# A change to a kernel

A Trainium2 kernel in raw Bass. Each change is traced through the code before it is run; then its result is given, and at the end why.

## The kernel

This version passes the check below. Parts that the changes do not touch are left out, as marked.

~~~python
from contextlib import ExitStack
import numpy as np
import concourse.bass as bass
from concourse import mybir
F32 = mybir.dt.float32
F32R = mybir.dt.float32r
F16 = mybir.dt.float16
BF16 = mybir.dt.bfloat16
I32 = mybir.dt.int32
ALU = mybir.AluOpType
ACT = mybir.ActivationFunctionType
P = 128
N = 384
F = 1024
H = 16
D = F // H
NT = N // P
KT = F // P
PAIRS = H // 2
E = 6528
ET = E // P
EG = 4
GROUPS = -(-ET // EG)
DST_ROW = 64
NW = 3 + 3 + 1
SLABS = NW * KT
HALF = 512
GS = F // HALF
KS = KT // GS
RAW = 3
RING = 4
AHEAD = RING - 1
HOTS = 2 * EG
EPS = 1e-5
LOW = -3.0e38
SCALE = 1.0 / float(np.sqrt(D))
EXP0 = 24
assert SCALE == 0.125 and H * D == F and ET * P == E and EXP0 + 4 * ET < 254
V0, VV0, Q0, K0, QK0, O0 = 0, KT, 2 * KT, 3 * KT, 4 * KT, 6 * KT
BQ, BK, BV, BIQ, BIK, BIV = (n * KT for n in range(6))
UNITS_FIRST = 2
UNITS_OF_SLAB = [2, 1, 1, 2, 1, 1, 2, 1]
assert UNITS_FIRST + sum(UNITS_OF_SLAB) == GROUPS
def tiles_of(group):
    return range(group * EG, min((group + 1) * EG, ET))
def gat_kernel(nc, slabs, x, edge_cols, edge_rows, edge_weights, biases, bo, out):
    with ExitStack() as ctx:
        def sb(name, shape, dt):
            return ctx.enter_context(nc.sbuf_tensor(name, shape, dt))
        def sem(name):
            return ctx.enter_context(nc.semaphore(name))
        x_sb = sb("x_sb", [P, NT, F], F32)
        a_hi = sb("a_hi", [P, KT, N], F32R)
        a_lo = sb("a_lo", [P, KT, N], F32R)
        b_hi = sb("b_hi", [P, KT, N], F32R)
        b_lo = sb("b_lo", [P, KT, N], F32R)
        c_hi = sb("c_hi", [P, KT, N], F32R)
        c_lo = sb("c_lo", [P, KT, N], F32R)
        v2 = sb("v2", [P, NT, PAIRS, 4, D], F32R)
        raw = sb("raw", [P, RAW, F], F32)
        w_hi = sb("w_hi", [P, RING, F], F32R)
        w_lo = sb("w_lo", [P, RING, F], F32R)
        qk_hi = sb("qk_hi", [P, 2, 2, N], F32R)
        qk_lo = sb("qk_lo", [P, 2, 2, N], F32R)
        work = sb("work", [P, NT * N + N], F32)
        prob = sb("prob", [P, 2, NT, N], F32)
        pt_hi = sb("pt_hi", [P, NT, N], F32R)
        pt_lo = sb("pt_lo", [P, NT, N], F32R)
        head_out = sb("head_out", [P, N], F32)
        bo_sb = sb("bo_sb", [P, F], F32)
        bias = sb("bias", [P, 6 * KT], F32)
        cols_i = sb("cols_i", [P, 3, ET], I32)
        cols = sb("cols", [P, 2, ET], F32)
        rows_i = sb("rows_i", [P, P], I32)
# ... lines 75 to 81 left out
        type3 = sb("type3", [P, ET], I32)
        cls_e = sb("cls_e", [P, ET], I32)
        tile_expo = sb("tile_expo", [P, ET], F32)
        hot_dst = sb("hot_dst", [P, HOTS, N], BF16)
        iota = sb("iota", [P, N], F16)
        select = sb("select", [P, ET], F16)
        above = sb("above", [P, P], F16)
        ident = sb("ident", [P, P], F32)
        ew = sb("ew", [P, 4], F32)
        sp = sb("sp", [P, 5, 4], F32)
        stats = sb("stats", [P, NT, 2, 6], F32)
        mean_var = sb("mean_var", [P, NT, 2], F32)
        var_eps = sb("var_eps", [P, NT], F32)
        minus_half = sb("minus_half", [P, NT], F32)
        rstd = sb("rstd", [P, NT], F32)
        shift = sb("shift", [P, NT], F32)
        row_max = sb("row_max", [P, 2, NT], F32)
        neg_max = sb("neg_max", [P, 2, NT], F32)
        row_sum = sb("row_sum", [P, 2, NT], F32)
        row_inv = sb("row_inv", [P, 2, NT], F32)
        y = x_sb
        assert HOTS * N * 2 == (NT + 1) * N * 4
        hot_src = work[:, :].bitcast(BF16).rearrange("p (r n) -> p r n", n=N)
        mask = work[:, 0:NT * N].rearrange("p (t n) -> p t n", n=N)
        half_sum = work[:, NT * N:(NT + 1) * N]
        diag = prob[:, 0]
        pick = prob
        winner = x_sb[:, 0:2, :].rearrange("p a b -> p (a b)")[:, 0:NT * N].rearrange("p (t n) -> p t n", n=N)
        cls = x_sb[:, 1:3, :].rearrange("p a b -> p (a b)")[:, 2 * F - NT * N:].bitcast(I32).rearrange("p (t n) -> p t n", n=N)
        bank = [ctx.enter_context(nc.psum_tensor(f"bank{i}", [P, HALF], F32)) for i in range(8)]
        mask_bank = bank[0:3]
        key_bank = bank[6:8]
        h_bank = bank[3:6]
        tile_bank = bank[3:5]
        v2_bank = [bank[5:8], bank[0:3]]
        score_bank = bank[0:3]
        pt_bank = bank[5:8]
        pair_bank = bank[3]
        head_bank = bank[4]
        out_bank = [bank[0:3], bank[5:8]]
        edges_in, small_in, bo_in, y_in = sem("edges_in"), sem("small_in"), sem("bo_in"), sem("y_in")
        x_in = [sem(f"x_in{t}") for t in range(NT)]
        slab_in = [sem(f"slab_in{r}") for r in range(RAW)]
        const_step, iota_ok, select_ok, above_ok = sem("const_step"), sem("iota_ok"), sem("select_ok"), sem("above_ok")
# ... lines 126 to 130 left out
        sp_step, sp_in, sp_exp, sp_ln, sp_ok = sem("sp_step"), sem("sp_in"), sem("sp_exp"), sem("sp_ln"), sem("sp_ok")
        mask_step, mask_ok = sem("mask_step"), sem("mask_ok")
        stats_step, stats_agg, var_ok, rstd_ok, shift_ok, h_ok = (
            sem("stats_step"), sem("stats_agg"), sem("var_ok"), sem("rstd_ok"), sem("shift_ok"), sem("h_ok"))
        h_turned, h_hi, h_lo = sem("h_turned"), sem("h_hi"), sem("h_lo")
        slab_hi, slab_lo, slab_used = sem("slab_hi"), sem("slab_lo"), sem("slab_used")
        tile_hi, tile_lo = sem("tile_hi"), sem("tile_lo")
        v2_done, v2_hi, v2_lo = sem("v2_done"), sem("v2_hi"), sem("v2_lo")
        score_done, masked, neg_max_ok = sem("score_done"), sem("masked"), sem("neg_max_ok")
        exp_done, inv_ok, prob_ok = sem("exp_done"), sem("inv_ok"), sem("prob_ok")
        pt_done, pt_hi_ok, pt_lo_ok = sem("pt_done"), sem("pt_hi_ok"), sem("pt_lo_ok")
        head_done, half_ok, head_sum, head_hi, head_lo = (
            sem("head_done"), sem("half_ok"), sem("head_sum"), sem("head_hi"), sem("head_lo"))
        y_ok, out_done, out_ok, stored = sem("y_ok"), sem("out_done"), sem("out_ok"), sem("stored")
        block = ctx.enter_context(nc.Block())
        def tile_place(t):
            stage, j = t // KT, t % KT
            if stage < 3:
                hi, lo, b = [(b_hi, b_lo, BV), (b_hi, b_lo, BQ), (c_hi, c_lo, BK)][stage]
                return hi[:, j, :], lo[:, j, :], b + j, tile_bank[t % 2]
            pair, which = (t - 3 * KT) // 2, t % 2
            return (qk_hi[:, pair % 2, which, :], qk_lo[:, pair % 2, which, :],
                    (BIQ, BIK)[which] + pair, pair_bank)
        def slab_of(t):
            return t if t < KT else t + KT
        def rows_of(h):
            own = (h % 2) * D
            return slice(own, own + D), slice(D - own, 2 * D - own)
        @block.sync
        def _(sp_eng):
            for t in range(NT):
                sp_eng.dma_start(x_sb[:, t, :], x[t * P:(t + 1) * P, :]).then_inc(x_in[t], 16)
            for s in range(SLABS):
                if s >= RAW:
                    sp_eng.wait_ge(slab_hi, s - RAW + 1)
                    sp_eng.wait_ge(slab_lo, s - RAW + 1)
                sp_eng.dma_start(raw[:, s % RAW, :], slabs[s]).then_inc(slab_in[s % RAW], 16)
                if s == VV0 + RAW:
                    sp_eng.wait_ge(h_turned, KT)
                    sp_eng.wait_ge(mask_ok, 1)
                    for t in range(NT):
                        sp_eng.dma_start(y[:, t, :], x[t * P:(t + 1) * P, :]).then_inc(y_in, 16)
            for g in range(GS):
                for t in range(NT):
                    sp_eng.wait_ge(out_ok, g * NT + t + 1)
                    sp_eng.dma_start(out[t * P:(t + 1) * P, g * HALF:(g + 1) * HALF],
# ... lines 177 to 179 left out
        def _(pool):
# ... lines 181 to 200 left out
                nc.gpsimd.affine_select(out=diag[:, t, :], in_=diag[:, t, :], compare_op=ALU.not_equal,
                                        fill=2.0 ** (EXP0 - 1 - 127), base=t * P, pattern=[[-1, N]],
                                        channel_multiplier=1).then_inc(diag_ok, 1)
            pool.wait_ge(var_ok, 1)
            nc.gpsimd.tensor_tensor(rstd[:], var_eps[:], minus_half[:], ALU.pow).then_inc(rstd_ok, 1)
            def split_lo(s):
                pool.wait_ge(slab_hi, s + 1)
                if s >= RING:
                    pool.wait_ge(slab_used, s - RING + 1)
                nc.gpsimd.tensor_tensor(w_lo[:, s % RING, :], raw[:, s % RAW, :],
                                        w_hi[:, s % RING, :].bitcast(F32), ALU.subtract).then_inc(slab_lo, 1)
            def pair_lo_part(pair):
                pool.wait_ge(head_hi, pair + 1)
                nc.gpsimd.tensor_tensor(a_lo[:, pair, :], head_out[:], a_hi[:, pair, :].bitcast(F32),
                                        ALU.subtract).then_inc(head_lo, 1)
            for s in range(QK0 + 2 + AHEAD):
                split_lo(s)
                if s == Q0 + AHEAD:
                    pool.wait_ge(y_in, 16 * NT)
                    pool.wait_ge(bo_in, 16)
                    for t in range(NT):
                        nc.gpsimd.tensor_tensor(y[:, t, :], y[:, t, :], bo_sb[:], ALU.add).then_inc(y_ok, 1)
            for i in range(H + 1):
                s = QK0 + 2 + AHEAD + i
                if s < O0 + RING:
                    split_lo(s)
                if i >= 3 and i % 2 == 1:
                    pair_lo_part((i - 3) // 2)
                if i < H:
                    pool.wait_ge(inv_ok, i + 1)
                    for t in range(NT):
                        nc.gpsimd.tensor_scalar(prob[:, i % 2, t, :], prob[:, i % 2, t, :],
                                                row_inv[:, i % 2, t:t + 1], 1.0, ALU.mult,
                                                ALU.mult).then_inc(prob_ok, 1)
            pair_lo_part(PAIRS - 1)
            for s in range(O0 + RING, SLABS):
                split_lo(s)
        @block.scalar
        def _(act):
            act.dma_start(cols_i[:], edge_cols).then_inc(edges_in, 16)
            act.dma_start(rows_i[:], edge_rows).then_inc(edges_in, 16)
            act.dma_start(ew[:], edge_weights.rearrange("(a n) -> a n", a=1).to_broadcast([P, 4])).then_inc(small_in, 16)
            act.dma_start(bias[:], biases).then_inc(small_in, 16)
            act.dma_start(bo_sb[:], bo.rearrange("(a n) -> a n", a=1).to_broadcast([P, F])).then_inc(bo_in, 16)
            act.wait_ge(sp_in, 1)
            nc.scalar.activation(sp[:, 2, :], sp[:, 1, :], ACT.Exp).then_inc(sp_exp, 1)
            act.wait_ge(sp_exp, 1)
            nc.scalar.activation(sp[:, 3, :], sp[:, 2, :], ACT.Ln, bias=1.0).then_inc(sp_ln, 1)
            act.wait_ge(shift_ok, 1)
            for t in range(NT):
                nc.scalar.activation(x_sb[:, t, :], x_sb[:, t, :], ACT.Relu, scale=rstd[:, t:t + 1],
                                     bias=shift[:, t:t + 1]).then_inc(h_ok, 1)
            def split_hi(s):
                act.wait_ge(slab_in[s % RAW], 16 * (s // RAW + 1))
                if s >= RING:
                    act.wait_ge(slab_used, s - RING + 1)
                nc.scalar.activation(w_hi[:, s % RING, :], raw[:, s % RAW, :], ACT.Copy).then_inc(slab_hi, 1)
            def tile_hi_part(t):
                hi, _, b, psum = tile_place(t)
                act.wait_ge(slab_used, slab_of(t) + 1)
                nc.scalar.activation(hi, psum[:, 0:N], ACT.Identity, bias=bias[:, b:b + 1]).then_inc(tile_hi, 1)
            split_hi(0)
            for k in range(KT):
                act.wait_ge(h_turned, k + 1)
                nc.scalar.activation(a_hi[:, k, :], h_bank[k % 3][:, 0:N], ACT.Copy).then_inc(h_hi, 1)
            for s in range(1, AHEAD):
                split_hi(s)
            act.wait_ge(small_in, 32)
            for s in range(QK0 + 2):
                split_hi(s + AHEAD)
                if s < VV0:
                    tile_hi_part(s)
                elif s < Q0:
                    g, k = (s - VV0) // KS, (s - VV0) % KS
                    if k == KS - 1:
                        for t in range(NT):
# ... lines 277 to 286 left out
                    tile_hi_part(s - KT)
            def pair_hi_part(pair):
                act.wait_ge(head_sum, 2 * pair + 2)
                nc.scalar.activation(a_hi[:, pair, :], head_out[:], ACT.Copy).then_inc(head_hi, 1)
            for i in range(H + 1):
                if i >= 3 and i % 2 == 1:
                    pair_hi_part((i - 3) // 2)
# ... lines 294 to 300 left out
                        nc.scalar.activation(prob[:, i % 2, t, :], prob[:, i % 2, t, :], ACT.Exp, scale=SCALE,
                                             bias=neg_max[:, i % 2, t:t + 1],
                                             accum_out=row_sum[:, i % 2, t:t + 1]).then_inc(exp_done, 1)
                if QK0 + 2 + AHEAD + i < O0 + RING:
                    split_hi(QK0 + 2 + AHEAD + i)
                if i < 2 * PAIRS - 2:
                    tile_hi_part(3 * KT + 2 + i)
                if i >= 1:
                    own, other = rows_of(i - 1)
                    act.wait_ge(head_done, i)
                    b = BIV + (i - 1) // 2
                    nc.scalar.activation(half_sum[own, :], head_bank[other, 0:N], ACT.Identity,
                                         bias=bias[own, b:b + 1]).then_inc(half_ok, 1)
            pair_hi_part(PAIRS - 1)
            for s in range(O0 + RING, SLABS):
                split_hi(s)
        @block.vector
        def _(dve):
            dve.wait_ge(edges_in, 32)
# ... lines 320 to 326 left out
            dve.wait_ge(tile_expo_ok, 1)
            dve.wait_ge(edge_step, 4)
            nc.vector.tensor_tensor(expo[:], cls_e[:], tile_expo[:], ALU.add).then_inc(edge_step, 1)
            for t in range(NT):
                dve.wait_ge(x_in[t], 16)
                for b in range(2):
                    nc.vector.bn_stats(stats[:, t, b, :], x_sb[:, t, b * HALF:(b + 1) * HALF]).then_inc(stats_step, 1)
                dve.wait_ge(stats_step, 2 * (t + 1))
                nc.vector.bn_aggr(mean_var[:, t, :], stats[:, t, :, :]).then_inc(stats_agg, 1)
            dve.wait_ge(stats_agg, NT)
            nc.vector.tensor_scalar(var_eps[:], mean_var[:, :, 1], EPS, None, ALU.add).then_inc(var_ok, 1)
            dve.wait_ge(small_in, 32)
            nc.vector.tensor_scalar(sp[:, 0, :], ew[:], -1.0, None, ALU.mult).then_inc(sp_step, 1)
            dve.wait_ge(sp_step, 1)
            nc.vector.tensor_tensor(sp[:, 1, :], sp[:, 0, :], ew[:], ALU.min).then_inc(sp_in, 1)
            nc.vector.tensor_scalar(sp[:, 4, :], ew[:], 0.0, None, ALU.max).then_inc(sp_step, 1)
            dve.wait_ge(rstd_ok, 1)
            nc.vector.scalar_tensor_tensor(shift[:], mean_var[:, :, 0], -1.0, rstd[:],
                                           op0=ALU.mult, op1=ALU.mult).then_inc(shift_ok, 1)
            dve.wait_ge(sp_ln, 1)
            dve.wait_ge(sp_step, 2)
            nc.vector.tensor_tensor(sp[:, 0, :], sp[:, 3, :], sp[:, 4, :], ALU.add).then_inc(sp_step, 1)
            dve.wait_ge(sp_step, 3)
            nc.vector.tensor_scalar(sp[:, 1, :], sp[:, 0, :], 1.0 / SCALE, None, ALU.mult).then_inc(sp_ok, 1)
            def edge_unit(g):
                tiles = tiles_of(g)
                dve.wait_ge(keys_done, g + 1)
# ... lines 354 to 377 left out
                                            ALU.mult).then_inc(hot_ok, 1)
            def tile_lo_part(t):
                hi, lo, b, psum = tile_place(t)
                dve.wait_ge(tile_hi, t + 1)
                nc.vector.scalar_tensor_tensor(lo, psum[:, 0:N], bias[:, b:b + 1], hi.bitcast(F32),
                                               op0=ALU.add, op1=ALU.subtract).then_inc(tile_lo, 1)
            def build_mask():
                dve.wait_ge(hot_used, ET)
                dve.wait_ge(diag_ok, NT)
# ... lines 387 to 405 left out
                nc.vector.tensor_tensor(a_lo[:, k, :], h_bank[k % 3][:, 0:N], a_hi[:, k, :].bitcast(F32),
                                        ALU.subtract).then_inc(h_lo, 1)
            unit = UNITS_FIRST
            for s in range(QK0 + 2):
                if s < VV0:
                    for _ in range(UNITS_OF_SLAB[s]):
                        edge_unit(unit)
                        unit += 1
                    tile_lo_part(s)
                    if s == VV0 - 1:
                        build_mask()
                elif s < Q0:
                    g, k = (s - VV0) // KS, (s - VV0) % KS
# ... lines 419 to 427 left out
            for i in range(H + 1):
# ... lines 429 to 443 left out
                        nc.vector.tensor_tensor(pt_lo[:, m, :], pt_bank[m][:, 0:N], pt_hi[:, m, :].bitcast(F32),
                                                ALU.subtract).then_inc(pt_lo_ok, 1)
                if i < H:
                    dve.wait_ge(exp_done, (i + 1) * NT)
                    nc.vector.reciprocal(row_inv[:, i % 2, :], row_sum[:, i % 2, :]).then_inc(inv_ok, 1)
                if i < 2 * PAIRS - 2:
                    tile_lo_part(3 * KT + 2 + i)
                if i >= 1:
                    own, _ = rows_of(i - 1)
                    dve.wait_ge(half_ok, i)
                    if i >= 3:
                        dve.wait_ge(head_lo, (i - 1) // 2)
                    nc.vector.tensor_tensor(head_out[own, :], head_bank[own, 0:N], half_sum[own, :],
                                            ALU.add).then_inc(head_sum, 1)
            for g in range(GS):
                for t in range(NT):
                    if t < NT - 1:
                        dve.wait_ge(out_done, g * (NT - 1) + t + 1)
                    else:
                        dve.wait_ge(slab_used, O0 + (g + 1) * KS)
                    if g == t == 0:
                        dve.wait_ge(y_ok, NT)
                    part = slice(g * HALF, (g + 1) * HALF)
                    nc.vector.tensor_tensor(y[:, t, part], out_bank[g][t][:, :], y[:, t, part],
                                            ALU.add).then_inc(out_ok, 1)
        @block.tensor
        def _(pe):
            def products(psum, w, a, first, last):
                nc.tensor.matmul(psum, w[0], a[0], start=first, stop=False)
                nc.tensor.matmul(psum, w[0], a[1], start=False, stop=False)
                return nc.tensor.matmul(psum, w[1], a[0], start=False, stop=last)
            def keys(g):
                for t in tiles_of(g):
                    mm = nc.tensor.matmul(key_bank[g % 2][:, (t % EG) * P:(t % EG + 1) * P],
                                          select[:, t:t + 1].to_broadcast([P, P]), rows[:], start=True, stop=True)
                mm.then_inc(keys_done, 1)
# ... lines 480 to 487 left out
                    pe.wait_ge(later_ok, tiles_of(g)[-1] + 1)
                    keys(g + 2)
            def split_slab(s):
                pe.wait_ge(slab_hi, s + 1)
                pe.wait_ge(slab_lo, s + 1)
                return w_hi[:, s % RING, :], w_lo[:, s % RING, :]
            def tile(t, a_h, a_l):
                hi, lo = split_slab(slab_of(t))
                if t >= 3 * KT:
                    pe.wait_ge(tile_lo, t)
                elif t >= 2:
                    pe.wait_ge(tile_lo, t - 1)
                psum = tile_place(t)[3]
                for k in range(KT):
                    c = slice(k * P, (k + 1) * P)
                    mm = products(psum[:, 0:N], (hi[:, c], lo[:, c]), (a_h[:, k, :], a_l[:, k, :]), k == 0, k == KT - 1)
                mm.then_inc(slab_used, 1)
            def moving(s, base, a_h, a_l, banks, done):
# ... lines 506 to 518 left out
            pe.wait_ge(select_ok, 1)
            keys(0)
            keys(1)
            for g in range(UNITS_FIRST):
                edge_unit(g)
            pe.wait_ge(h_ok, NT)
            pe.wait_ge(ident_ok, 1)
            for k in range(KT):
                if k >= 3:
                    pe.wait_ge(h_lo, k - 2)
                for t in range(NT):
                    mm = nc.tensor.transpose(h_bank[k % 3][:, t * P:(t + 1) * P], x_sb[:, t, k * P:(k + 1) * P], ident[:])
                mm.then_inc(h_turned, 1)
            pe.wait_ge(h_lo, KT)
            unit = UNITS_FIRST
            for t in range(KT):
                tile(t, a_hi, a_lo)
# ... lines 536 to 546 left out
            def pair_tile(t):
                if t % 2 == 0:
                    tile(t, b_hi, b_lo)
                else:
                    tile(t, c_hi, c_lo)
            def scores(h):
                own, _ = rows_of(h)
                turn = h // 2 % 2
                if h % 2 == 0:
                    pe.wait_ge(tile_lo, 3 * KT + h + 2)
                for n in range(NT):
                    if h >= 1:
                        pe.wait_ge(masked, (h - 1) * NT + n + 1)
                    m = slice(n * P, (n + 1) * P)
                    products(score_bank[n][:, 0:N], (qk_hi[own, turn, 0, m], qk_lo[own, turn, 0, m]),
                             (qk_hi[own, turn, 1, :], qk_lo[own, turn, 1, :]), True, True).then_inc(score_done, 1)
            def turn_probs(h):
                pe.wait_ge(prob_ok, (h + 1) * NT)
                for m in range(NT):
# ... lines 566 to 571 left out
            def heads_values(h):
                pair = h // 2
                if h >= 1:
                    pe.wait_ge(head_sum, h)
                for m in range(NT):
                    pe.wait_ge(pt_lo_ok, h * NT + m + 1)
                    w = v2[:, m, pair, 2 * (h % 2):2 * (h % 2) + 2, :]
                    nc.tensor.matmul(head_bank[:, 0:N], w, pt_hi[:, m, :], start=(m == 0), stop=False)
                    mm = nc.tensor.matmul(head_bank[:, 0:N], w, pt_lo[:, m, :], start=False, stop=(m == NT - 1))
                mm.then_inc(head_done, 1)
            pe.wait_ge(v2_lo, GS * NT)
            pair_tile(3 * KT)
            pair_tile(3 * KT + 1)
            for i in range(H + 1):
                if i < H:
                    scores(i)
                if i >= 1:
                    turn_probs(i - 1)
                if i < H - 2:
                    pair_tile(3 * KT + 2 + i)
                if i >= 1:
                    heads_values(i - 1)
            for s in range(O0, SLABS):
                if s < O0 + KS:
                    pe.wait_ge(head_lo, GS * (s - O0 + 1))
                moving(s, O0, a_hi, a_lo, out_bank, out_done)
def kernel(x, src, dst, edge_type_5, L0_gnn_edge_type_weights, L0_gnn_wq, L0_gnn_bq, L0_gnn_wk, L0_gnn_bk,
           L0_gnn_wv, L0_gnn_bv, L0_gnn_wiq, L0_gnn_biq, L0_gnn_wik, L0_gnn_bik, L0_gnn_wiv, L0_gnn_biv,
           L0_gnn_wo, L0_gnn_bo):
# ... lines 601 to 612 left out
    biases = np.concatenate([np.asarray(b).reshape(KT, P) for b in (
        L0_gnn_bq, L0_gnn_bk, L0_gnn_bv, L0_gnn_biq, L0_gnn_bik, L0_gnn_biv)]).T
# ... lines 615 to 621 left out
    args = [nc.dram_tensor(name, a.shape, mybir.dt.from_np(a.dtype), kind="ExternalInput").ap()
            for name, a in arrays.items()]
    out = nc.dram_tensor("out_y", (N, F), F32, kind="ExternalOutput").ap()
# ... lines 625 to 627 left out
~~~

## The check

Each version is built for the chip and then run in the instruction-level simulator with its race detector on. The run must end, and the outputs must be finite and agree with the reference within bounds. A version can fail by a data race, a semaphore race, a deadlock, NaN or inf, wrong values, a read of memory that it has not written, or a refusal by the build. The simulator fills memory that was never written with NaN and refuses most reads of bytes that still belong to an earlier tile.

## Change 1, to the kernel above

~~~diff
--- before.py
+++ after.py
@@ -38,8 +38,9 @@
 assert SCALE == 0.125 and H * D == F and ET * P == E and EXP0 + 4 * ET < 254
 V0, VV0, Q0, K0, QK0, O0 = 0, KT, 2 * KT, 3 * KT, 4 * KT, 6 * KT
 BQ, BK, BV, BIQ, BIK, BIV = (n * KT for n in range(6))
-UNITS_FIRST = 2
-UNITS_OF_SLAB = [2, 1, 1, 2, 1, 1, 2, 1]
+UNITS_FIRST = 1
+UNITS_OF_SLAB = [2, 1, 2, 1, 2, 1, 2, 1]
+TILES_AHEAD = 3
 assert UNITS_FIRST + sum(UNITS_OF_SLAB) == GROUPS
 def tiles_of(group):
     return range(group * EG, min((group + 1) * EG, ET))
@@ -60,14 +61,14 @@
         raw = sb("raw", [P, RAW, F], F32)
         w_hi = sb("w_hi", [P, RING, F], F32R)
         w_lo = sb("w_lo", [P, RING, F], F32R)
-        qk_hi = sb("qk_hi", [P, 2, 2, N], F32R)
-        qk_lo = sb("qk_lo", [P, 2, 2, N], F32R)
+        q2 = sb("q2", [P, 2, 2, N], F32R)
+        k2_hi = sb("k2_hi", [P, 2, 2, N], F32R)
+        k2_lo = sb("k2_lo", [P, 2, 2, N], F32R)
         work = sb("work", [P, NT * N + N], F32)
         prob = sb("prob", [P, 2, NT, N], F32)
         pt_hi = sb("pt_hi", [P, NT, N], F32R)
         pt_lo = sb("pt_lo", [P, NT, N], F32R)
-        head_out = sb("head_out", [P, N], F32)
-        bo_sb = sb("bo_sb", [P, F], F32)
+        work2 = sb("work2", [P, NT * N + N], F32)
         bias = sb("bias", [P, 6 * KT], F32)
         cols_i = sb("cols_i", [P, 3, ET], I32)
         cols = sb("cols", [P, 2, ET], F32)
@@ -82,7 +83,6 @@
         type3 = sb("type3", [P, ET], I32)
         cls_e = sb("cls_e", [P, ET], I32)
         tile_expo = sb("tile_expo", [P, ET], F32)
-        hot_dst = sb("hot_dst", [P, HOTS, N], BF16)
         iota = sb("iota", [P, N], F16)
         select = sb("select", [P, ET], F16)
         above = sb("above", [P, P], F16)
@@ -104,6 +104,9 @@
         hot_src = work[:, :].bitcast(BF16).rearrange("p (r n) -> p r n", n=N)
         mask = work[:, 0:NT * N].rearrange("p (t n) -> p t n", n=N)
         half_sum = work[:, NT * N:(NT + 1) * N]
+        hot_dst = work2[:, :].bitcast(BF16).rearrange("p (r n) -> p r n", n=N)
+        bo_sb = work2[:, 0:F]
+        head_out = work2[:, F:F + N]
         diag = prob[:, 0]
         pick = prob
         winner = x_sb[:, 0:2, :].rearrange("p a b -> p (a b)")[:, 0:NT * N].rearrange("p (t n) -> p t n", n=N)
@@ -118,8 +121,8 @@
         pt_bank = bank[5:8]
         pair_bank = bank[3]
         head_bank = bank[4]
-        out_bank = [bank[0:3], bank[5:8]]
-        edges_in, small_in, bo_in, y_in = sem("edges_in"), sem("small_in"), sem("bo_in"), sem("y_in")
+        out_bank = [[bank[3], bank[0], bank[1]], [bank[2], bank[5], bank[6]]]
+        edges_in, small_in, y_in = sem("edges_in"), sem("small_in"), sem("y_in")
         x_in = [sem(f"x_in{t}") for t in range(NT)]
         slab_in = [sem(f"slab_in{r}") for r in range(RAW)]
         const_step, iota_ok, select_ok, above_ok = sem("const_step"), sem("iota_ok"), sem("select_ok"), sem("above_ok")
@@ -134,7 +137,7 @@
             sem("stats_step"), sem("stats_agg"), sem("var_ok"), sem("rstd_ok"), sem("shift_ok"), sem("h_ok"))
         h_turned, h_hi, h_lo = sem("h_turned"), sem("h_hi"), sem("h_lo")
         slab_hi, slab_lo, slab_used = sem("slab_hi"), sem("slab_lo"), sem("slab_used")
-        tile_hi, tile_lo = sem("tile_hi"), sem("tile_lo")
+        tile_hi, tile_lo, k2_step = sem("tile_hi"), sem("tile_lo"), sem("k2_step")
         v2_done, v2_hi, v2_lo = sem("v2_done"), sem("v2_hi"), sem("v2_lo")
         score_done, masked, neg_max_ok = sem("score_done"), sem("masked"), sem("neg_max_ok")
         exp_done, inv_ok, prob_ok = sem("exp_done"), sem("inv_ok"), sem("prob_ok")
@@ -149,8 +152,21 @@
                 hi, lo, b = [(b_hi, b_lo, BV), (b_hi, b_lo, BQ), (c_hi, c_lo, BK)][stage]
                 return hi[:, j, :], lo[:, j, :], b + j, tile_bank[t % 2]
             pair, which = (t - 3 * KT) // 2, t % 2
-            return (qk_hi[:, pair % 2, which, :], qk_lo[:, pair % 2, which, :],
-                    (BIQ, BIK)[which] + pair, pair_bank)
+            return None, None, (BIQ, BIK)[which] + pair, bank[4] if t - 3 * KT in (1, 3) else pair_bank
+        def tile_hi_count(t):
+            return t + 1 + max(0, t + 1 - 3 * KT)
+        def split_place(s):
+            j = s - O0 - KS
+            if j < 0:
+                return w_hi[:, s % RING, :], w_lo[:, s % RING, :]
+            hi, lo = (b_hi, b_lo) if j < 3 else (c_hi, c_lo)
+            part = slice(j % 3 * F, (j % 3 + 1) * F)
+            return tuple(a[:, :, :].rearrange("p k n -> p (k n)")[:, part] for a in (hi, lo))
+        def wait_split_place(eng, s):
+            if s >= O0 + KS:
+                eng.wait_ge(slab_used, O0)
+            elif s >= RING:
+                eng.wait_ge(slab_used, s - RING + 1)
         def slab_of(t):
             return t if t < KT else t + KT
         def rows_of(h):
@@ -158,18 +174,23 @@
             return slice(own, own + D), slice(D - own, 2 * D - own)
         @block.sync
         def _(sp_eng):
+            sp_eng.dma_start(rows_i[:], edge_rows).then_inc(edges_in, 16)
+            sp_eng.dma_start(cols_i[:], edge_cols).then_inc(edges_in, 16)
             for t in range(NT):
                 sp_eng.dma_start(x_sb[:, t, :], x[t * P:(t + 1) * P, :]).then_inc(x_in[t], 16)
             for s in range(SLABS):
                 if s >= RAW:
-                    sp_eng.wait_ge(slab_hi, s - RAW + 1)
                     sp_eng.wait_ge(slab_lo, s - RAW + 1)
                 sp_eng.dma_start(raw[:, s % RAW, :], slabs[s]).then_inc(slab_in[s % RAW], 16)
-                if s == VV0 + RAW:
+                if s == 0:
+                    sp_eng.dma_start(bias[:], biases).then_inc(small_in, 16)
+                    sp_eng.dma_start(ew[:], edge_weights.rearrange("(a n) -> a n", a=1).to_broadcast([P, 4])).then_inc(small_in, 16)
+                if s == Q0 + 2:
                     sp_eng.wait_ge(h_turned, KT)
                     sp_eng.wait_ge(mask_ok, 1)
                     for t in range(NT):
                         sp_eng.dma_start(y[:, t, :], x[t * P:(t + 1) * P, :]).then_inc(y_in, 16)
+                    sp_eng.dma_start(bo_sb, bo.rearrange("(a n) -> a n", a=1).to_broadcast([P, F])).then_inc(y_in, 16)
             for g in range(GS):
                 for t in range(NT):
                     sp_eng.wait_ge(out_ok, g * NT + t + 1)
@@ -201,75 +222,74 @@
                 nc.gpsimd.affine_select(out=diag[:, t, :], in_=diag[:, t, :], compare_op=ALU.not_equal,
                                         fill=2.0 ** (EXP0 - 1 - 127), base=t * P, pattern=[[-1, N]],
                                         channel_multiplier=1).then_inc(diag_ok, 1)
-            pool.wait_ge(var_ok, 1)
-            nc.gpsimd.tensor_tensor(rstd[:], var_eps[:], minus_half[:], ALU.pow).then_inc(rstd_ok, 1)
+            for t in range(NT):
+                pool.wait_ge(var_ok, t + 1)
+                nc.gpsimd.tensor_tensor(rstd[:, t:t + 1], var_eps[:, t:t + 1], minus_half[:, 0:1],
+                                        ALU.pow).then_inc(rstd_ok, 1)
             def split_lo(s):
                 pool.wait_ge(slab_hi, s + 1)
-                if s >= RING:
-                    pool.wait_ge(slab_used, s - RING + 1)
-                nc.gpsimd.tensor_tensor(w_lo[:, s % RING, :], raw[:, s % RAW, :],
-                                        w_hi[:, s % RING, :].bitcast(F32), ALU.subtract).then_inc(slab_lo, 1)
+                hi, lo = split_place(s)
+                nc.gpsimd.tensor_tensor(lo, raw[:, s % RAW, :], hi.bitcast(F32), ALU.subtract).then_inc(slab_lo, 1)
             def pair_lo_part(pair):
                 pool.wait_ge(head_hi, pair + 1)
-                nc.gpsimd.tensor_tensor(a_lo[:, pair, :], head_out[:], a_hi[:, pair, :].bitcast(F32),
+                nc.gpsimd.tensor_tensor(a_lo[:, pair, :], head_out, a_hi[:, pair, :].bitcast(F32),
                                         ALU.subtract).then_inc(head_lo, 1)
-            for s in range(QK0 + 2 + AHEAD):
+            for s in range(QK0 + TILES_AHEAD + AHEAD):
                 split_lo(s)
-                if s == Q0 + AHEAD:
-                    pool.wait_ge(y_in, 16 * NT)
-                    pool.wait_ge(bo_in, 16)
+                if s == Q0 + 2 * AHEAD:
+                    pool.wait_ge(y_in, 16 * (NT + 1))
                     for t in range(NT):
-                        nc.gpsimd.tensor_tensor(y[:, t, :], y[:, t, :], bo_sb[:], ALU.add).then_inc(y_ok, 1)
+                        nc.gpsimd.tensor_tensor(y[:, t, :], y[:, t, :], bo_sb, ALU.add).then_inc(y_ok, 1)
             for i in range(H + 1):
-                s = QK0 + 2 + AHEAD + i
-                if s < O0 + RING:
-                    split_lo(s)
                 if i >= 3 and i % 2 == 1:
                     pair_lo_part((i - 3) // 2)
                 if i < H:
-                    pool.wait_ge(inv_ok, i + 1)
                     for t in range(NT):
+                        pool.wait_ge(inv_ok, i * NT + t + 1)
                         nc.gpsimd.tensor_scalar(prob[:, i % 2, t, :], prob[:, i % 2, t, :],
                                                 row_inv[:, i % 2, t:t + 1], 1.0, ALU.mult,
                                                 ALU.mult).then_inc(prob_ok, 1)
+                split_lo(QK0 + TILES_AHEAD + AHEAD + i)
             pair_lo_part(PAIRS - 1)
-            for s in range(O0 + RING, SLABS):
-                split_lo(s)
+            split_lo(SLABS - 1)
         @block.scalar
         def _(act):
-            act.dma_start(cols_i[:], edge_cols).then_inc(edges_in, 16)
-            act.dma_start(rows_i[:], edge_rows).then_inc(edges_in, 16)
-            act.dma_start(ew[:], edge_weights.rearrange("(a n) -> a n", a=1).to_broadcast([P, 4])).then_inc(small_in, 16)
-            act.dma_start(bias[:], biases).then_inc(small_in, 16)
-            act.dma_start(bo_sb[:], bo.rearrange("(a n) -> a n", a=1).to_broadcast([P, F])).then_inc(bo_in, 16)
-            act.wait_ge(sp_in, 1)
-            nc.scalar.activation(sp[:, 2, :], sp[:, 1, :], ACT.Exp).then_inc(sp_exp, 1)
-            act.wait_ge(sp_exp, 1)
-            nc.scalar.activation(sp[:, 3, :], sp[:, 2, :], ACT.Ln, bias=1.0).then_inc(sp_ln, 1)
-            act.wait_ge(shift_ok, 1)
-            for t in range(NT):
-                nc.scalar.activation(x_sb[:, t, :], x_sb[:, t, :], ACT.Relu, scale=rstd[:, t:t + 1],
-                                     bias=shift[:, t:t + 1]).then_inc(h_ok, 1)
             def split_hi(s):
                 act.wait_ge(slab_in[s % RAW], 16 * (s // RAW + 1))
-                if s >= RING:
-                    act.wait_ge(slab_used, s - RING + 1)
-                nc.scalar.activation(w_hi[:, s % RING, :], raw[:, s % RAW, :], ACT.Copy).then_inc(slab_hi, 1)
+                wait_split_place(act, s)
+                nc.scalar.activation(split_place(s)[0], raw[:, s % RAW, :], ACT.Copy).then_inc(slab_hi, 1)
             def tile_hi_part(t):
                 hi, _, b, psum = tile_place(t)
                 act.wait_ge(slab_used, slab_of(t) + 1)
-                nc.scalar.activation(hi, psum[:, 0:N], ACT.Identity, bias=bias[:, b:b + 1]).then_inc(tile_hi, 1)
-            split_hi(0)
+                if t < 3 * KT:
+                    nc.scalar.activation(hi, psum[:, 0:N], ACT.Identity, bias=bias[:, b:b + 1]).then_inc(tile_hi, 1)
+                    return
+                turn, dst = (t - 3 * KT) // 2 % 2, (q2, k2_hi)[t % 2]
+                for h in range(2):
+                    own, _ = rows_of(h)
+                    nc.scalar.activation(dst[own, turn, h, :], psum[own, 0:N], ACT.Identity,
+                                         bias=bias[own, b:b + 1]).then_inc(tile_hi, 1)
+            for t in range(NT):
+                if t == NT - 1:
+                    split_hi(0)
+                act.wait_ge(shift_ok, t + 1)
+                nc.scalar.activation(x_sb[:, t, :], x_sb[:, t, :], ACT.Relu, scale=rstd[:, t:t + 1],
+                                     bias=shift[:, t:t + 1]).then_inc(h_ok, 1)
             for k in range(KT):
                 act.wait_ge(h_turned, k + 1)
                 nc.scalar.activation(a_hi[:, k, :], h_bank[k % 3][:, 0:N], ACT.Copy).then_inc(h_hi, 1)
             for s in range(1, AHEAD):
                 split_hi(s)
             act.wait_ge(small_in, 32)
-            for s in range(QK0 + 2):
+            for s in range(QK0 + TILES_AHEAD):
                 split_hi(s + AHEAD)
                 if s < VV0:
                     tile_hi_part(s)
+                    if s == 2:
+                        act.wait_ge(sp_in, 1)
+                        nc.scalar.activation(sp[:, 2, :], sp[:, 1, :], ACT.Exp).then_inc(sp_exp, 1)
+                        act.wait_ge(sp_exp, 1)
+                        nc.scalar.activation(sp[:, 3, :], sp[:, 2, :], ACT.Ln, bias=1.0).then_inc(sp_ln, 1)
                 elif s < Q0:
                     g, k = (s - VV0) // KS, (s - VV0) % KS
                     if k == KS - 1:
@@ -287,7 +307,7 @@
                     tile_hi_part(s - KT)
             def pair_hi_part(pair):
                 act.wait_ge(head_sum, 2 * pair + 2)
-                nc.scalar.activation(a_hi[:, pair, :], head_out[:], ACT.Copy).then_inc(head_hi, 1)
+                nc.scalar.activation(a_hi[:, pair, :], head_out, ACT.Copy).then_inc(head_hi, 1)
             for i in range(H + 1):
                 if i >= 3 and i % 2 == 1:
                     pair_hi_part((i - 3) // 2)
@@ -301,10 +321,9 @@
                         nc.scalar.activation(prob[:, i % 2, t, :], prob[:, i % 2, t, :], ACT.Exp, scale=SCALE,
                                              bias=neg_max[:, i % 2, t:t + 1],
                                              accum_out=row_sum[:, i % 2, t:t + 1]).then_inc(exp_done, 1)
-                if QK0 + 2 + AHEAD + i < O0 + RING:
-                    split_hi(QK0 + 2 + AHEAD + i)
-                if i < 2 * PAIRS - 2:
-                    tile_hi_part(3 * KT + 2 + i)
+                split_hi(QK0 + TILES_AHEAD + AHEAD + i)
+                if i < H - TILES_AHEAD:
+                    tile_hi_part(3 * KT + TILES_AHEAD + i)
                 if i >= 1:
                     own, other = rows_of(i - 1)
                     act.wait_ge(head_done, i)
@@ -312,8 +331,7 @@
                     nc.scalar.activation(half_sum[own, :], head_bank[other, 0:N], ACT.Identity,
                                          bias=bias[own, b:b + 1]).then_inc(half_ok, 1)
             pair_hi_part(PAIRS - 1)
-            for s in range(O0 + RING, SLABS):
-                split_hi(s)
+            split_hi(SLABS - 1)
         @block.vector
         def _(dve):
             dve.wait_ge(edges_in, 32)
@@ -327,27 +345,33 @@
             dve.wait_ge(tile_expo_ok, 1)
             dve.wait_ge(edge_step, 4)
             nc.vector.tensor_tensor(expo[:], cls_e[:], tile_expo[:], ALU.add).then_inc(edge_step, 1)
+            def shift_part(t):
+                dve.wait_ge(rstd_ok, t + 1)
+                nc.vector.scalar_tensor_tensor(shift[:, t:t + 1], mean_var[:, t, 0:1], -1.0, rstd[:, t:t + 1],
+                                               op0=ALU.mult, op1=ALU.mult).then_inc(shift_ok, 1)
             for t in range(NT):
                 dve.wait_ge(x_in[t], 16)
                 for b in range(2):
                     nc.vector.bn_stats(stats[:, t, b, :], x_sb[:, t, b * HALF:(b + 1) * HALF]).then_inc(stats_step, 1)
                 dve.wait_ge(stats_step, 2 * (t + 1))
                 nc.vector.bn_aggr(mean_var[:, t, :], stats[:, t, :, :]).then_inc(stats_agg, 1)
-            dve.wait_ge(stats_agg, NT)
-            nc.vector.tensor_scalar(var_eps[:], mean_var[:, :, 1], EPS, None, ALU.add).then_inc(var_ok, 1)
-            dve.wait_ge(small_in, 32)
-            nc.vector.tensor_scalar(sp[:, 0, :], ew[:], -1.0, None, ALU.mult).then_inc(sp_step, 1)
-            dve.wait_ge(sp_step, 1)
-            nc.vector.tensor_tensor(sp[:, 1, :], sp[:, 0, :], ew[:], ALU.min).then_inc(sp_in, 1)
-            nc.vector.tensor_scalar(sp[:, 4, :], ew[:], 0.0, None, ALU.max).then_inc(sp_step, 1)
-            dve.wait_ge(rstd_ok, 1)
-            nc.vector.scalar_tensor_tensor(shift[:], mean_var[:, :, 0], -1.0, rstd[:],
-                                           op0=ALU.mult, op1=ALU.mult).then_inc(shift_ok, 1)
-            dve.wait_ge(sp_ln, 1)
-            dve.wait_ge(sp_step, 2)
-            nc.vector.tensor_tensor(sp[:, 0, :], sp[:, 3, :], sp[:, 4, :], ALU.add).then_inc(sp_step, 1)
-            dve.wait_ge(sp_step, 3)
-            nc.vector.tensor_scalar(sp[:, 1, :], sp[:, 0, :], 1.0 / SCALE, None, ALU.mult).then_inc(sp_ok, 1)
+                dve.wait_ge(stats_agg, t + 1)
+                nc.vector.tensor_scalar(var_eps[:, t:t + 1], mean_var[:, t, 1:2], EPS, None, ALU.add).then_inc(var_ok, 1)
+                if t >= 1:
+                    shift_part(t - 1)
+            shift_part(NT - 1)
+            def softplus_in():
+                dve.wait_ge(small_in, 32)
+                nc.vector.tensor_scalar(sp[:, 0, :], ew[:], -1.0, None, ALU.mult).then_inc(sp_step, 1)
+                nc.vector.tensor_scalar(sp[:, 4, :], ew[:], 0.0, None, ALU.max).then_inc(sp_step, 1)
+                dve.wait_ge(sp_step, 1)
+                nc.vector.tensor_tensor(sp[:, 1, :], sp[:, 0, :], ew[:], ALU.min).then_inc(sp_in, 1)
+            def softplus_out():
+                dve.wait_ge(sp_ln, 1)
+                dve.wait_ge(sp_step, 2)
+                nc.vector.tensor_tensor(sp[:, 0, :], sp[:, 3, :], sp[:, 4, :], ALU.add).then_inc(sp_step, 1)
+                dve.wait_ge(sp_step, 3)
+                nc.vector.tensor_scalar(sp[:, 1, :], sp[:, 0, :], 1.0 / SCALE, None, ALU.mult).then_inc(sp_ok, 1)
             def edge_unit(g):
                 tiles = tiles_of(g)
                 dve.wait_ge(keys_done, g + 1)
@@ -378,9 +402,29 @@
                                             ALU.mult).then_inc(hot_ok, 1)
             def tile_lo_part(t):
                 hi, lo, b, psum = tile_place(t)
-                dve.wait_ge(tile_hi, t + 1)
-                nc.vector.scalar_tensor_tensor(lo, psum[:, 0:N], bias[:, b:b + 1], hi.bitcast(F32),
-                                               op0=ALU.add, op1=ALU.subtract).then_inc(tile_lo, 1)
+                if t < 3 * KT:
+                    dve.wait_ge(tile_hi, t + 1)
+                    nc.vector.scalar_tensor_tensor(lo, psum[:, 0:N], bias[:, b:b + 1], hi.bitcast(F32),
+                                                   op0=ALU.add, op1=ALU.subtract).then_inc(tile_lo, 1)
+                    return
+                pair, is_k = (t - 3 * KT) // 2, t % 2
+                turn = pair % 2
+                for h in range(2):
+                    own, other = rows_of(h)
+                    dve.wait_ge(tile_hi, tile_hi_count(t) - 1 + h)
+                    hi = (q2, k2_hi)[is_k][own, turn, h, :].bitcast(F32)
+                    lo = k2_lo[own, turn, h, :] if is_k else q2[other, turn, h, :]
+                    last = nc.vector.scalar_tensor_tensor(lo, psum[own, 0:N], bias[own, b:b + 1], hi, op0=ALU.add,
+                                                          op1=ALU.subtract)
+                    if is_k:
+                        last.then_inc(k2_step, 1)
+                        nc.vector.tensor_copy(k2_hi[other, turn, h, :], hi)
+                if is_k:
+                    for h in range(2):
+                        own, other = rows_of(h)
+                        dve.wait_ge(k2_step, 2 * pair + h + 1)
+                        last = nc.vector.tensor_copy(k2_lo[other, turn, h, :], k2_lo[own, turn, h, :].bitcast(F32))
+                last.then_inc(tile_lo, 1)
             def build_mask():
                 dve.wait_ge(hot_used, ET)
                 dve.wait_ge(diag_ok, NT)
@@ -406,12 +450,16 @@
                 nc.vector.tensor_tensor(a_lo[:, k, :], h_bank[k % 3][:, 0:N], a_hi[:, k, :].bitcast(F32),
                                         ALU.subtract).then_inc(h_lo, 1)
             unit = UNITS_FIRST
-            for s in range(QK0 + 2):
+            for s in range(QK0 + TILES_AHEAD):
                 if s < VV0:
                     for _ in range(UNITS_OF_SLAB[s]):
                         edge_unit(unit)
                         unit += 1
                     tile_lo_part(s)
+                    if s == 1:
+                        softplus_in()
+                    if s == 4:
+                        softplus_out()
                     if s == VV0 - 1:
                         build_mask()
                 elif s < Q0:
@@ -444,10 +492,11 @@
                         nc.vector.tensor_tensor(pt_lo[:, m, :], pt_bank[m][:, 0:N], pt_hi[:, m, :].bitcast(F32),
                                                 ALU.subtract).then_inc(pt_lo_ok, 1)
                 if i < H:
-                    dve.wait_ge(exp_done, (i + 1) * NT)
-                    nc.vector.reciprocal(row_inv[:, i % 2, :], row_sum[:, i % 2, :]).then_inc(inv_ok, 1)
-                if i < 2 * PAIRS - 2:
-                    tile_lo_part(3 * KT + 2 + i)
+                    for t in range(NT):
+                        dve.wait_ge(exp_done, i * NT + t + 1)
+                        nc.vector.reciprocal(row_inv[:, i % 2, t:t + 1], row_sum[:, i % 2, t:t + 1]).then_inc(inv_ok, 1)
+                if i < H - TILES_AHEAD:
+                    tile_lo_part(3 * KT + TILES_AHEAD + i)
                 if i >= 1:
                     own, _ = rows_of(i - 1)
                     dve.wait_ge(half_ok, i)
@@ -455,14 +504,10 @@
                         dve.wait_ge(head_lo, (i - 1) // 2)
                     nc.vector.tensor_tensor(head_out[own, :], head_bank[own, 0:N], half_sum[own, :],
                                             ALU.add).then_inc(head_sum, 1)
+            dve.wait_ge(y_ok, NT)
             for g in range(GS):
                 for t in range(NT):
-                    if t < NT - 1:
-                        dve.wait_ge(out_done, g * (NT - 1) + t + 1)
-                    else:
-                        dve.wait_ge(slab_used, O0 + (g + 1) * KS)
-                    if g == t == 0:
-                        dve.wait_ge(y_ok, NT)
+                    dve.wait_ge(out_done, g * NT + t + 1)
                     part = slice(g * HALF, (g + 1) * HALF)
                     nc.vector.tensor_tensor(y[:, t, part], out_bank[g][t][:, :], y[:, t, part],
                                             ALU.add).then_inc(out_ok, 1)
@@ -488,17 +533,18 @@
                     pe.wait_ge(later_ok, tiles_of(g)[-1] + 1)
                     keys(g + 2)
             def split_slab(s):
-                pe.wait_ge(slab_hi, s + 1)
                 pe.wait_ge(slab_lo, s + 1)
-                return w_hi[:, s % RING, :], w_lo[:, s % RING, :]
+                return split_place(s)
             def tile(t, a_h, a_l):
                 hi, lo = split_slab(slab_of(t))
-                if t >= 3 * KT:
+                if t >= 3 * KT + 4:
                     pe.wait_ge(tile_lo, t)
                 elif t >= 2:
                     pe.wait_ge(tile_lo, t - 1)
                 psum = tile_place(t)[3]
                 for k in range(KT):
+                    if t == 0:
+                        pe.wait_ge(h_lo, k + 1)
                     c = slice(k * P, (k + 1) * P)
                     mm = products(psum[:, 0:N], (hi[:, c], lo[:, c]), (a_h[:, k, :], a_l[:, k, :]), k == 0, k == KT - 1)
                 mm.then_inc(slab_used, 1)
@@ -519,17 +565,17 @@
             pe.wait_ge(select_ok, 1)
             keys(0)
             keys(1)
-            for g in range(UNITS_FIRST):
-                edge_unit(g)
             pe.wait_ge(h_ok, NT)
             pe.wait_ge(ident_ok, 1)
             for k in range(KT):
+                if k == 3:
+                    for g in range(UNITS_FIRST):
+                        edge_unit(g)
                 if k >= 3:
                     pe.wait_ge(h_lo, k - 2)
                 for t in range(NT):
                     mm = nc.tensor.transpose(h_bank[k % 3][:, t * P:(t + 1) * P], x_sb[:, t, k * P:(k + 1) * P], ident[:])
                 mm.then_inc(h_turned, 1)
-            pe.wait_ge(h_lo, KT)
             unit = UNITS_FIRST
             for t in range(KT):
                 tile(t, a_hi, a_lo)
@@ -550,7 +596,6 @@
                 else:
                     tile(t, c_hi, c_lo)
             def scores(h):
-                own, _ = rows_of(h)
                 turn = h // 2 % 2
                 if h % 2 == 0:
                     pe.wait_ge(tile_lo, 3 * KT + h + 2)
@@ -558,8 +603,10 @@
                     if h >= 1:
                         pe.wait_ge(masked, (h - 1) * NT + n + 1)
                     m = slice(n * P, (n + 1) * P)
-                    products(score_bank[n][:, 0:N], (qk_hi[own, turn, 0, m], qk_lo[own, turn, 0, m]),
-                             (qk_hi[own, turn, 1, :], qk_lo[own, turn, 1, :]), True, True).then_inc(score_done, 1)
+                    nc.tensor.matmul(score_bank[n][:, 0:N], q2[:, turn, h % 2, m], k2_hi[:, turn, h % 2, :],
+                                     start=True, stop=False)
+                    nc.tensor.matmul(score_bank[n][:, 0:N], q2[:, turn, h % 2, m], k2_lo[:, turn, h % 2, :],
+                                     start=False, stop=True).then_inc(score_done, 1)
             def turn_probs(h):
                 pe.wait_ge(prob_ok, (h + 1) * NT)
                 for m in range(NT):
@@ -573,28 +620,56 @@
                 pair = h // 2
                 if h >= 1:
                     pe.wait_ge(head_sum, h)
+                else:
+                    pe.wait_ge(tile_lo, 3 * KT + 4)
                 for m in range(NT):
                     pe.wait_ge(pt_lo_ok, h * NT + m + 1)
                     w = v2[:, m, pair, 2 * (h % 2):2 * (h % 2) + 2, :]
                     nc.tensor.matmul(head_bank[:, 0:N], w, pt_hi[:, m, :], start=(m == 0), stop=False)
                     mm = nc.tensor.matmul(head_bank[:, 0:N], w, pt_lo[:, m, :], start=False, stop=(m == NT - 1))
                 mm.then_inc(head_done, 1)
+            def out_part(g, n, ks):
+                m = slice(n * P, (n + 1) * P)
+                for k in ks:
+                    s, b = O0 + g * KS + k // GS, k % GS
+                    pe.wait_ge(head_lo, k + 1)
+                    hi, lo = split_slab(s)
+                    c = slice(b * HALF, (b + 1) * HALF)
+                    mm = products(out_bank[g][n][:, :], (a_hi[:, k, m], a_lo[:, k, m]), (hi[:, c], lo[:, c]),
+                                  k == 0, k == KT - 1)
+                if k == KT - 1:
+                    mm.then_inc(out_done, 1)
             pe.wait_ge(v2_lo, GS * NT)
-            pair_tile(3 * KT)
-            pair_tile(3 * KT + 1)
+            for t in range(TILES_AHEAD):
+                pair_tile(3 * KT + t)
             for i in range(H + 1):
                 if i < H:
                     scores(i)
+                if i == H:
+                    out_part(0, 2, range(0, KT - 2))
                 if i >= 1:
                     turn_probs(i - 1)
-                if i < H - 2:
-                    pair_tile(3 * KT + 2 + i)
+                if i < H - TILES_AHEAD:
+                    pair_tile(3 * KT + TILES_AHEAD + i)
+                elif i == H - 3:
+                    pe.wait_ge(tile_lo, 5 * KT)
+                    out_part(0, 0, range(0, 4))
+                elif i == H - 2:
+                    out_part(0, 0, range(4, KT - 2))
+                elif i == H - 1:
+                    pe.wait_ge(masked, H * NT)
+                    out_part(0, 1, range(0, KT - 2))
+                else:
+                    for n in range(NT):
+                        out_part(0, n, [KT - 2])
                 if i >= 1:
                     heads_values(i - 1)
-            for s in range(O0, SLABS):
-                if s < O0 + KS:
-                    pe.wait_ge(head_lo, GS * (s - O0 + 1))
-                moving(s, O0, a_hi, a_lo, out_bank, out_done)
+            out_part(1, 0, range(0, KT - 1))
+            for n in range(NT):
+                out_part(0, n, [KT - 1])
+            out_part(1, 0, [KT - 1])
+            out_part(1, 1, range(KT))
+            out_part(1, 2, range(KT))
 def kernel(x, src, dst, edge_type_5, L0_gnn_edge_type_weights, L0_gnn_wq, L0_gnn_bq, L0_gnn_wk, L0_gnn_bk,
            L0_gnn_wv, L0_gnn_bv, L0_gnn_wiq, L0_gnn_biq, L0_gnn_wik, L0_gnn_bik, L0_gnn_wiv, L0_gnn_biv,
            L0_gnn_wo, L0_gnn_bo):
~~~

### Trace

1. The diff, hunk by hunk.
   - Units: `UNITS_FIRST` 1, eight slabs of 12 units, `TILES_AHEAD = 3`.
   - Buffers: `qk_*` become `q2`, `k2_hi`, `k2_lo`; `hot_dst`, `bo_sb`, `head_out` become views of `work2`.
   - `out_bank` is [3,0,1] and [2,5,6]; `bo_in` goes, `k2_step` comes.
   - `split_place` puts slabs O0+KS and later into `b_*`, `c_*`.
   - sync takes the edge, bias and `ew` loads, drops the `slab_hi` wait, and moves y and bo to s == Q0+2.
   - Pool, scalar: per-tile rstd, one split per head, two `tile_hi` steps per pair tile.
   - Vector: per-tile shift, softplus inside the slab loop, half-array copies, per-tile reciprocal.
   - Tensor: `h_lo` waits move into tile 0; two-matmul scores; `out_part` replaces `moving` for O.

2. Units. ET = 51, EG = 4, GROUPS = 13; 1 + (2+1+2+1+2+1+2+1) = 13. Closed.

3. Space. `q2`, `k2_hi`, `k2_lo` are 3 x 6144 = 18432 bytes against 12288. `work2` is 1536 x 4 = 6144; removed are 1536 + 4096 + `hot_dst` 8 x 384 x 2 = 6144, so 11776. Net: +6144 - 5632 = +512 bytes. The printed large buffers: x 12288; a, b, c 6 x 12288 = 73728; v2 3x8x4x64x4 = 24576; raw 12288; w 32768; qk set 18432; work 6144; prob 9216; pt 9216; work2 6144. Sum 204800. Small ones: bias 192, cols_i 612, cols 408, rows_i 512, type3 204, cls_e 204, tile_expo 204, iota 768, select 102, above 256, ident 512, ew 16, sp 80, stats 144, mean_var 24, and seven small ones near 120. That is about 4360, total 209160. Usable per the Trainium skill's SBUF page is about 208 KiB = 212992. Lines 75 to 81 hold `rows`, `later`, `expo` and others: about seven tensors. With about 3,600 bytes left, `rows` in fp16 takes 256 and per-ET ones about 204 each, so seven fit. The old total passed with 512 fewer; nothing printed exceeds the limit.

4. Views. `bo_sb = work2[:, 0:F]` and `head_out = work2[:, 1024:1408]` do not overlap. bo is written after `mask_ok` >= 1; the mask builder waits `hot_used` >= ET = 51, so hot_dst reads are over. `head_out` is first written at i = 1. Closed.

5. The sync queue. s = Q0+2 = 18 issues y after `mask_ok`. Slab 18 needs `slab_lo` >= 16. Pool waits `y_in` >= 64 after split_lo(22); slabs 19 to 22 are issued behind the y DMAs and depend on `slab_lo` up to 20, before Pool's wait. No cycle. `y_in` is 3 + 1 DMAs = 64, a full count. Removing the `slab_hi` wait is covered: `slab_lo` s follows `slab_hi` s+1 in Pool, and Pool runs in order. y overwrites x_sb, which holds `winner` and `cls`; `mask_ok` covers them as before.

6. Is w_lo's dropped `slab_used` wait safe? split_lo waits `slab_hi` s+1, and split_hi waited `slab_used` >= s-3 before incrementing. Transitive, closed.

7. Slab counts. O0 = 48, KS = 4, SLABS = 56. Loop s to QK0+3 = 35 with +AHEAD: Pool does 0..37. Scalar does split 1, 2 then s+3 = 3..37. Heads: 38+i for i 0..16 gives 38..54, then 55. Closed. RING limits: split_hi(38+i) at i waits `slab_used` >= 35+i. Tensor at iteration i runs pair_tile(27+i), which is slab 35+i; before it slabs 0..34+i are used, count 35+i. At i = 0 it needs 35: done. At i = 13, slab 51 waits 48: pair_tile 39 (slab 47) is issued at i = 12. At i = 14..16 and end, slabs 52 to 55 wait `slab_used` >= 48.

8. Slab 52 overwrites `b_hi[:, 0..2]` flat. The last readers of b are tiles 24, 26, ..., 38 (slabs to 46), all complete at `slab_used` 48. c: read by odd tiles to 39. j = 0..2 use b, parts 0..3071 of KT*N = 3072; j = 3 uses c part 0..1023. Closed. Slabs 48..51 sit in ring slots 0..3 and are never replaced. w_hi/w_lo slot of slab 48 = slab 44's, used. Raw: slot s % 3, guarded by `slab_lo`. Closed.

9. `tile_hi` counts. For t < 24, t+1. For t = 24: `tile_hi_count` = 26; waits 25 then 26. Scalar increments: 24 + 2 per tile. t = 25: 28, waits 27, 28. Correct. `tile_lo` one per tile: last of two instructions for q. For q, h = 0's subtract has no increment; is h = 1's increment enough? Vector executes strict FIFO, but the Trainium skill says a VectorE read-after-write on the same engine needs a semaphore; here the consumer is on Tensor and waits for the later instruction's completion, in-order on one strict FIFO queue with a DRAIN between.

10. k path: the subtract writes `k2_lo[own]`, +1 `k2_step`; then the copy of `hi` to `k2_hi[other]`. Later copies wait `k2_step` >= 2*pair+h+1: pair 0: 1, 2; pair 7: 15, 16. Fine; each subtract increments once. The last copy increments `tile_lo`; `k2_hi` copies precede it.

11. Partition offsets: the q subtract reads psum[own], bias[own], q2[own] and writes q2[other]: inputs share the start quadrant, so no refusal by two SBUF inputs in different quadrants. Value: the contraction over 128 rows is own: q_hi*k and other: q_lo*k, both halves of k2 filled. For h = 0: q_hi at 0:64, q_lo at 64:128; k2_hi both halves, k2_lo both. Product (q_hi+q_lo)(k_hi+k_lo). Correct. Is the fp32r write of `tensor_copy` of a float32 view legal? dst F32R holding already rounded values; `k2_lo` too. Fine.

12. Turn reuse. Tile 28 (pair 2, turn 0) overwrites q2 read by scores of heads 0 and 1. Before, tile 3KT+2+i ran ahead 2; now 3+i. i = 0: tile 27 (pair 1 k, turn 1), fresh. i = 1: tile 28, pair 2, turn 0, writes q2[:, 0, both h]. Tensor issues scores(0), scores(1), then tile 28 matmuls, then `slab_used`; scalar waits that, and matmuls finish in order. i = 3: tile 30, pair 3, turn 1, after scores(2), scores(3). i = 2: tile 29 turn 0, after scores(1). Closed.

13. Banks for pair tiles. t-24 in (1, 3) uses bank 4, others bank 3. Waits: t = 24: `tile_lo` >= 23, so tile 22 (bank 3) is evacuated. Tile 23 used tile_bank[1] = bank 4. t = 25 waits 24: tile 23 evacuated. t = 26, bank 3, waits 25: tile 24 read. t = 27, bank 4, waits 26: tile 25 read. t = 28 waits 28. heads_values(0) waits `tile_lo` >= 28, bank 4 free of tile 27. t = 28 at i = 1 comes before heads_values(0). But V2 banks [5:8] and [0:3] are separate. Scores at bank 0..2 wait `v2_lo` 6. Closed.

14. Does the `tile_lo` order deadlock? scores(0) waits `tile_lo` >= 26; scores(2) 28. Vector runs tiles 24..26 in its loop and 27 at i = 0 after exp and reciprocal; heads_values(0) at i = 1 waits 28: vector gives that at i = 0. scores(2) at i = 2 needs 28. scores(14): 40, and vector tile 39 is at i = 12. Pair tile 28 at i = 1 waits 28. Tensor i = 1 turn_probs(0) precedes it and needs only `prob_ok`. Closed.

15. Scalar at iteration i: exp(i), split_hi(38+i), tile_hi_part(27+i), half_sum(i-1). split_hi at i = 13 waits 48 = tile 39's slab from i = 12. At i = 12, split slab 50 waits 47: tile 38 at i = 11. At i = 14: 48. Pool: pair_lo, then prob, then split_lo(38+i). Tensor pair_tile(27+i) at i needs `slab_lo` 36+i, made by Pool at iteration i-3. Sync needs `slab_lo` only. Closed.

16. O projection. At i = 13: `tile_lo` >= 40; bank 3 is free; k 0..3 wait `head_lo` 4. Pair 3's head_lo: pair_lo_part(3) at i = 9. At i = 14: k 4, 5 need `head_lo` 6, pair 5 at Pool's i = 13, which needs `head_sum` 12, from vector's i = 12. k 5 needs slab 50: split_lo at i = 12. At i = 13 k up to 3 uses slab 49, i = 11. Closed. i = 15: `masked` 48 comes from vector on scores(15), already issued; out_part(0,1) uses bank 0, k to 5. i = 16: out_part(0,2), bank 1; `masked` covers all banks. Then k = 6 waits `head_lo` 7: pair 6 made at i = 15 from `head_sum` 14, vector's i = 14. Fine.

17. a_hi/a_lo overwrites: `a_hi[:, pair]` was x's input, consumed by V and V2/Q2 stages; the removed `h_lo` KT wait is replaced in tile 0. Open accumulation groups: banks 3, 0, 1 carry one group each, and scores/turns use 0..2 only before 16; bank 4 and 5..7 are separate. Group (1,0) uses bank 2, after `masked`; at i = 16 turn_probs(15) uses 5..7. out_part(1,1) on bank 5 needs `pt_lo_ok`: heads_values(15) waited all 48. `out_done` order: (0,0), (0,1), (0,2), (1,0), (1,1), (1,2) matches g*NT+t+1. Slab for g = 1: 52 + k//2; k = 6 needs slab 55, split after pair parts. out_part(1,0, 0..6) precedes pair 7's use, yet slab 55 follows only `head_hi` 8, which needs `head_sum` 16, already driven by heads_values(15). Closed.

18. Early phase. The transposes use h_bank 3..5; tile 0 writes bank 3 at start, now without `h_lo` KT before it. Bank 3 held transposes k = 0, 3, 6 (k % 3 == 0). Tile 0 at its k = 0 waits only `h_lo` >= 1. Does transpose k = 6's evacuation precede? In the transpose loop, k = 7 waits `h_lo` >= 5, the last wait. `h_lo` 5 means k = 4 evacuated. So tile 0's first matmul, `start=True` on bank 3, is ordered only after evacuation of k = 0..4, while k = 6 in bank 3 is read by scalar (`a_hi[:, 6]`) and vector (`a_lo[:, 6]`). Does another wait close it? tile(0) calls split_slab(0), `slab_lo` >= 1: scalar's split_hi(0) precedes the a_hi loop, and Pool's split follows it alone. tile_place(0) psum is `tile_bank[0]` = bank[3]. The k = 0 wait is satisfied at once; k = 1 waits 2, and so on to k = 6, waiting 7. The products for k = 0..4 therefore can overwrite bank 3 before transpose 6 is read.

19. Could edge units between intervene? Tensor goes transpose 7, `unit`, tile(0); edge_unit calls come after it. With UNITS_FIRST = 1 unit at k == 3, no help. So on the printed lines tensor writes bank 3 while activation k = 6 and the subtraction read it, with no ordering. Transpose 6 itself has just been issued two back, so the race is real in nearly any timing.

20. Forecast: the fault of step 18 is certain: nothing orders tile 0's first matmuls on bank 3 against the reads of `h_bank[0]` for k = 6. A race detector should report a data race early in the run; wrong values in `a_hi[:, 6, :]` would only follow. All else closed.

Verdict before the run: it fails with a data race (chance of passing: 5 in 100).

### Result

The version failed with a data race.

~~~text
PsumBankConflict: PSUM bank conflict (core 0): Activation READ(bank3) and the earlier PE WRITE(bank3) both use PSUM bank 3, partitions 0-31, and nothing orders them: the earlier instruction is PE instruction #52 and engine Activation is only synchronized with PE instructions through #45.
Prior Instruction I-2023 :  PE Matmult wait:S[h_lo]>=2 out=[dt.float32@bank3_set:[[512, 128], [1, 384]]] in=[dt.float32r@a_hi_set+384:[[3072, 128], [1, 384]], dt.float32r@w_hi_set+128:[[4096, 128], [1, 128]]] start_tensor_calc=False stop_tensor_calc=False tile_size=(128, 128) tile_position=(0, 0) 
Current Instruction I-474 : ACT Activation wait:S[h_turned]>=7 out=[dt.float32r@a_hi_set+2304:[[3072, 128], [1, 384]]] in=[dt.float32@bank3_set:[[512, 128], [1, 384]], 0, 1, 0] func=ActivationFunctionType.Copy  update:S[h_hi]++1
~~~

## Trying a fix

Steps 18 and 19 found it: the earlier PE matmult, waiting only for h_lo>=2, is tile 0's k = 1 product in bank3; the current Activation copies transpose k = 6, at h_turned>=7, from that bank. Tile 0 must start only after h_lo reaches 7.

~~~diff
--- before.py
+++ after.py
@@ -545,5 +545,5 @@
                 for k in range(KT):
                     if t == 0:
-                        pe.wait_ge(h_lo, k + 1)
+                        pe.wait_ge(h_lo, max(k + 1, KT - 1))
                     c = slice(k * P, (k + 1) * P)
                     mm = products(psum[:, 0:N], (hi[:, c], lo[:, c]), (a_h[:, k, :], a_l[:, k, :]), k == 0, k == KT - 1)
~~~

With h_lo at 7, scalar and vector have both read transpose 6, the last in bank 3, before tile 0 writes there. The k = 7 product still waits for 8, which also frees bank 4 for tile 1. No wait is circular: the two readers need only transposes already issued. The remaining risk is a later fault that the early stop hid, in the per-head splits, the borrowed buffers or the interleaved output groups; the recounted counts there close. Chance of passing: 85 in 100.

The patched version passed the check.

The run confirms that the order on bank 3 is closed and that no other fault shows in the simulator; the patched version was not run on a chip. The patch cures the fault. It gives up the overlap of tile 0's products for k = 0 to 5 with the last evacuations. That `h_lo` 7 also covers the scalar's read of transpose 6 rests on the vector's wait for `h_hi`, which must stand in the left-out lines; the passing run bears it out. Reordering `h_bank`, so that transpose 5 is the last in bank 3, would let tile 0 start at `h_lo` 6, but it would still need a wait for that count.

## Why change 1 failed

Two engines on one PSUM bank and quadrant need an order between them. The Trainium skill's PSUM page says that such an overlap raises an error, with wrong data. Before the change `pe.wait_ge(h_lo, KT)` gave that order; `pe.wait_ge(h_lo, k + 1)` covers the operand `a_hi[:, k, :]`, not the output bank. A chip would be harmed, since tile 0 may also overwrite transpose 6 before it is read (not run).

The trace in hindsight. The forecast was right, and step 18 decided it with the real cause.

- Step 17, "scores/turns use 0..2 only before 16": `pt_bank` is `bank[5:8]`, so the turns use banks 5 to 7.
- Step 17, "consumed by V and V2/Q2 stages": the V2 stage reads `b_hi, b_lo`, and `pair_tile` passes `b_hi, b_lo` or `c_hi, c_lo`, so neither the V2 nor the Q2 stage reads `a_hi`.
- Step 3, "seven small ones near 120": eight are printed, 4 x 12 + 4 x 24 = 144 bytes, making the small sum 4382 and the total 209182.

Step 3 also guessed the size of left-out tensors. The patched version settles space; it settles the bank 3/4 reuse and the deadlock doubts for the simulator only. The trace named no second fault.

To carry over. When one full wait before a PSUM bank's reuse is replaced by waits per operand slice, check separately, with counts, that the first write to the bank waits for the last evacuation of what that bank held.
